# Cross-attention, quantized feed-forward, autocorrelation attention and top-two mixture-of-experts feed-forward

A Trainium2 kernel in Tile, and a series of changes to it. Each change is traced through the code, then its result is given.

The activations of all 16 batches stay in the SBUF tile `x`. A first section runs cross-attention batch by batch while generators prepare later weights in the gaps. A quantized feed-forward follows, and then a second attention that averages correlations at each delay and mixes delayed values with normalized weights. For the routed feed-forward, each token's two expert choices are ranked, its rows are scattered into `xs_d` by indirect DMA, and `NF` tiles of 256 slots and `NH` tiles of 128 slots are each loaded with one expert's weights, multiplied, and scattered into `ys_d`, which `combine` reads back. Tile dependences order the engines, and manual dependences make every load of `xs_d` wait for every scatter into it.

## The inputs

The reference program's inputs, by name, type and shape:

~~~text
x: float32 [16, 256, 256]
ctx_1024: float32 [16, 256, 256]
mask_Bx1xSxS2_ik1: int32 [16, 1, 256, 256]
L0_xattn_W_out: float32 [256, 256]
L0_xattn_b_out: float32 [256]
L0_ffn_w1: float32 [1024, 256]
L0_ffn_b1: float32 [1024]
L0_ffn_w2: float32 [256, 1024]
L0_ffn_b2: float32 [256]
L1_xattn_Wq: float32 [256, 256]
L1_xattn_bq: float32 [256]
L1_xattn_Wk: float32 [256, 256]
L1_xattn_bk: float32 [256]
L1_xattn_Wv: float32 [256, 256]
L1_xattn_bv: float32 [256]
L1_xattn_Wo: float32 [256, 256]
L1_xattn_bo: float32 [256]
L1_ffn_Wfc_s: float32 [256, 1024]
L1_ffn_bfc_s: float32 [1024]
L1_ffn_Wproj_s: float32 [1024, 256]
L1_ffn_bproj_s: float32 [256]
L1_ffn_Wr: float32 [256, 8]
L1_ffn_Wfc: float32 [8, 256, 1024]
L1_ffn_bfc: float32 [8, 1024]
L1_ffn_Wproj: float32 [8, 1024, 256]
L1_ffn_bproj: float32 [8, 256]
~~~

## The kernel

This version passes the check below. Parts that the changes do not touch are left out, as marked.

~~~python
from contextlib import ExitStack
import concourse.bass as bass
import concourse.tile as tile
from concourse import bass_isa, mybir
from concourse._compat import with_exitstack
from concourse.masks import make_identity
F32 = mybir.dt.float32
BF16 = mybir.dt.bfloat16
I32 = mybir.dt.int32
U32 = mybir.dt.uint32
AF = mybir.ActivationFunctionType
ALU = mybir.AluOpType
AX = mybir.AxisListType
PSUM = bass.MemoryType.PSUM
DRAM = bass.MemoryType.DRAM
P = 128
LN_EPS = 1e-5
Q_EPS = 1e-8
MAGIC = 12582912.0
MASKED = -(2.0**62) * 1.359375
@with_exitstack
def tile_kernel(ctx: ExitStack, tc: tile.TileContext, io: dict, out: bass.AP):
    nc = tc.nc
    x_d, ctx_d, mask_d = io["x"], io["ctx_1024"], io["mask_Bx1xSxS2_ik1"]
    B, S, D = x_d.shape
    H, HD = 16, 16
    DC = D // P
    QT = S // P
    NT = B * QT
    F = io["L0_ffn_w1"].shape[0]
    FC = F // P
    NE = io["L1_ffn_Wr"].shape[1]
    TB = 4
    NB = NT // TB
    BPB = TB // QT
    TOPK = 6
    scale = 1.0 / float(D) ** 0.5
    big = ctx.enter_context(tc.tile_pool(name="big", bufs=1))
    const = ctx.enter_context(tc.tile_pool(name="const", bufs=1))
    small = ctx.enter_context(tc.tile_pool(name="small", bufs=4))
    until_moe = ctx.enter_context(ExitStack())
    early = until_moe.enter_context(tc.tile_pool(name="early", bufs=1, side="right"))
    kx = until_moe.enter_context(tc.tile_pool(name="kx", bufs=3, side="right"))
    dram = ctx.enter_context(tc.tile_pool(name="dram", bufs=1, space=DRAM))
    x = big.tile([P, NT, D], F32, tag="x", name="x")
    warm = const.tile([P, 1], F32, name="warm")
    def load_x(b0, b1):
        for b in range(b0, min(b1, B)):
            nc.sync.dma_start(
                x[:, b * QT : (b + 1) * QT, :], x_d[b].rearrange("(t p) d -> p t d", p=P)
            )
    load_x(0, 1)
    ident = const.tile([P, P], F32, name="ident")
    make_identity(nc, ident)
    ones16 = const.tile([P, P], BF16, name="ones16")
    nc.vector.memset(ones16, 1.0)
    ident16 = const.tile([P, P], BF16, name="ident16")
    nc.scalar.copy(ident16, ident)
    ones = const.tile([P, P], F32, name="ones")
    nc.vector.memset(ones, 1.0)
    ST = 256
    HT = ST // 2
    NPAIR = 2 * NT * P
    NF = -(-(NPAIR - NE * (ST - 1)) // ST)
    NH = (NPAIR + NE * (HT - 1)) // HT - 2 * NF
    MT = NF + NH
    tile_at = [2 * j if j < NF else NF + j for j in range(MT)]
    NCLR = -(-(2 * NF + NH) // 2)
    woutT = early.tile([P, DC, D], F32, name="woutT")
    w1T = early.tile([P, DC, F], BF16, name="w1T")
    w2T = early.tile([P, FC, D], BF16, name="w2T")
    sw1 = early.tile([P, FC], F32, name="sw1")
    def ln_stats(mv, t):
        st = small.tile([P, 6], F32, tag="bn", name=f"bn_{t}")
        nc.vector.bn_stats(st, x[:, t, :])
        nc.vector.bn_aggr(mv[:, t, :], st)
    def ln_rstd(rstd, mv, t0, n, who, by=1.0):
        ve = small.tile([P, n], F32, tag="ve", name=f"ve_{who}_{t0}")
        nc.vector.tensor_scalar(ve, mv[:, t0 : t0 + n, 1], LN_EPS, None, ALU.add)
        first = small.tile([P, n], I32, tag="r0", name=f"r0_{who}_{t0}")
        nc.vector.tensor_scalar(first, ve.bitcast(I32), -0.5, float(0x5F3759DF), ALU.mult, ALU.add)
        y = first.bitcast(F32)
        for i in range(3):
            last = i == 2
            k = by if last else 1.0
            u = small.tile([P, n], F32, tag="r1", name=f"r1_{who}_{t0}_{i}")
# ... lines 87 to 90 left out
    def ln_apply(dst, mv, rstd, t):
        nc.vector.tensor_scalar(
            dst, x[:, t, :], mv[:, t, 0:1], rstd[:, t : t + 1], ALU.subtract, ALU.mult
        )
    def new_stats(who):
        mv = const.tile([P, NT, 2], F32, tag="mv_" + who, name="mv_" + who)
        rstd = const.tile([P, NT], F32, tag="rstd_" + who, name="rstd_" + who)
        return mv, rstd
# ... lines 99 to 102 left out
    rmax1 = early.tile([P, NT], F32, name="rmax1")
    wkq = early.tile([P, DC, D], F32, name="wkq")
    wvo = early.tile([P, DC, D], F32, name="wvo")
    bkq = early.tile([P, DC], F32, name="bkq")
    kbq = early.tile([P, DC], F32, name="kbq")
    bvo3 = early.tile([P, D], BF16, name="bvo3")
    csum = early.tile([P, DC, B], F32, name="csum")
    with tc.tile_pool(name="pa", bufs=2) as pa, tc.tile_pool(
        name="ps_w", bufs=3, space=PSUM
    ) as ps_w, tc.tile_pool(name="ps_o", bufs=1, space=PSUM) as ps_o, tc.tile_pool(
        name="ps_m", bufs=1, space=PSUM
    ) as ps_m, tc.manual_schedule(engines={mybir.EngineType.PE}):
        def mtile(shape, name, dtype=F32):
            return ps_m.tile(shape, dtype, tag="m", name=name)
        def columns():
            bt = mtile([P, n_rows], "bt")
            nc.tensor.transpose(bt, brows, ident[:n_rows, :n_rows])
            nc.scalar.copy(bcol, bt)
            yield
        def prep_wout():
            wraw = pa.tile([P, DC, D], F32, tag="wout", bufs=1, name="wout_raw")
            nc.gpsimd.dma_start(wraw, io["L0_xattn_W_out"].rearrange("(c p) d -> p c d", p=P))
            yield
            for ec in range(DC):
                tp = mtile([P, DC, P], f"wo_t{ec}")
                for dc in range(DC):
                    nc.tensor.transpose(tp[:, dc, :], wraw[:, ec, dc * P : (dc + 1) * P], ident)
                nc.scalar.copy(woutT[:, :, ec * P : (ec + 1) * P], tp)
                yield
        integers = {}
        def quant_weight(w_d, s, who):
# ... lines 134 to 136 left out
            w = pa.tile([P, oc_n, n_in], F32, tag="wraw", bufs=1, name="w_" + who)
            nc.gpsimd.dma_start(w, w_d.rearrange("(c p) d -> p c d", p=P))
            yield
            for c in range(0, oc_n, step):
                nc.vector.tensor_reduce(
# ... lines 142 to 144 left out
                    op=ALU.max,
                    apply_absolute_value=True,
                )
                yield
            nc.vector.tensor_scalar(s, s, Q_EPS, 1.0 / 127.0, ALU.max, ALU.mult)
            r = small.tile([P, oc_n], F32, tag="wr" + who, bufs=1, name="r_" + who)
            nc.vector.reciprocal(r, s)
            for c in range(0, oc_n, step):
# ... lines 153 to 159 left out
                yield
            while who == "w2" and "w1_turned" not in integers:
                yield
            q = pa.tile([P, oc_n, n_in], BF16, tag="wq", bufs=1, name="q_" + who)
# ... lines 164 to 171 left out
        def turn_weight(wT, who):
            while who not in integers:
                yield
            q = integers[who]
            oc_n, ic_n = q.shape[1], q.shape[2] // P
            for oc in range(oc_n):
                for i0 in range(0, ic_n, 4):
# ... lines 179 to 185 left out
                    if oc + 1 == oc_n and i0 + n == ic_n:
                        integers[who + "_turned"] = True
                    yield
        sw2 = early.tile([P, DC], F32, name="sw2")
        def turned(w, wT, who):
            for ec in range(DC):
                tp = mtile([P, DC, P], f"{who}_t{ec}")
                for c in range(DC):
                    nc.tensor.transpose(tp[:, c, :], w[:, c, ec * P : (ec + 1) * P], ident)
                nc.scalar.copy(wT[:, ec, :], tp.rearrange("p c q -> p (c q)"))
                yield
        def product(dst, aT, b_):
# ... lines 198 to 208 left out
            yield
        def by_vector(dst, aT, at):
            pw = mtile([P, DC], dst.name + "_p")
            for c in range(DC):
                for ec in range(DC):
                    nc.tensor.matmul(
                        pw[:, c : c + 1],
                        aT[:, ec, c * P : (c + 1) * P],
                        bcol[:, at + ec : at + ec + 1],
                        start=(ec == 0),
                        stop=(ec == DC - 1),
# ... lines 220 to 222 left out
        def pair_weights():
            wT = [
                pa.tile([P, DC, D], F32, tag="turned", bufs=2, name=f"turned{i}") for i in range(2)
# ... lines 226 to 231 left out
            wvT = pa.tile([P, DC, D], F32, tag="turned", bufs=2, name="turned2")
            bvb = pa.tile([P, DC, P], F32, tag="dg", bufs=1, name="bvb")
# ... lines 234 to 243 left out
            left = pa.tile([P, D], F32, tag="bvo", bufs=1, name="bvo")
            nc.vector.tensor_tensor(left, pw, bo_row, ALU.add)
            nc.vector.memset(bvo3, 0.0)
            for i in range(3):
                part = pa.tile([P, D], BF16, tag="bvo_part", bufs=1, name=f"bvo_part{i}")
# ... lines 249 to 253 left out
        def background():
            yield from prep_wout()
            yield from columns()
            yield from pair_weights()
            yield from turn_weight(w1T, "w1")
            yield from turn_weight(w2T, "w2")
        def integer_weights():
            yield from quant_weight(io["L0_ffn_w1"], sw1, "w1")
            yield from quant_weight(io["L0_ffn_w2"], sw2, "w2")
        def stats0(b0, b1):
            t0, t1 = b0 * QT, b1 * QT
            for t in range(t0, t1):
                ln_stats(mv0, t)
            ln_rstd(rstd0, mv0, t0, t1 - t0, "0", scale)
        def stats_ahead():
            yield
            yield
            for b0, b1 in [(3, 4)] + [(b, b + 2) for b in range(4, B, 2)]:
                for b in range(b0, b1):
                    for t in range(b * QT, (b + 1) * QT):
                        ln_stats(mv0, t)
                    yield
                ln_rstd(rstd0, mv0, b0 * QT, (b1 - b0) * QT, "0", scale)
                yield
                for _ in range(0 if b0 == 3 else 5):
                    yield
        G = H // 4
        HP = 32
        cxps = [pa.tile([P, QT, H, HP], F32, tag=f"cxp{i}", bufs=1, name=f"cxp{i}") for i in range(4)]
        qps = [pa.tile([P, QT, H, HP], F32, tag=f"qp{i}", bufs=1, name=f"qp{i}") for i in range(2)]
        def clear_context(t_, eng):
            eng.memset(t_, 0.0)
            for g in range(G):
                eng.memset(t_[:, :, 4 * g : 4 * g + 4, HD + g : HD + g + 1], 1.0)
            eng.memset(t_[:, :, :, HD + G : HD + G + 1], 1.0)
# ... lines 289 to 291 left out
        mxcs = [pa.tile([P, QT, 4, HP], F32, tag=f"mxc{i}", bufs=1, name=f"mxc{i}") for i in range(2)]
# ... lines 293 to 305 left out
        def clear_slots(j0, j1, after):
            with tc.issue_after(after):
                for j in range(j0, min(j1, NCLR)):
                    nc.gpsimd.dma_start(
                        xs_d[j * ST : (j + 1) * ST, :].rearrange("(t p) d -> p t d", p=P), zero
                    )
        seqs, fetched = {}, {}
        order = {}
        def behind():
            return tc.issue_after(order["last"])
        def fetch(b):
            cx = pa.tile([P, QT, D], F32, tag="cx", bufs=2, name=f"cx{b}")
            nc.sync.dma_start(cx, ctx_d[b].rearrange("(t p) d -> p t d", p=P))
            mi = pa.tile([P, QT, S], I32, tag="mi", name=f"mi{b}")
            nc.sync.dma_start(mi, mask_d[b, 0].rearrange("(t p) k -> p t k", p=P))
            fetched[b] = cx, mi
        def prep(b):
# ... lines 323 to 335 left out
            mb = pa.tile([P, QT, S], BF16, tag="mb", bufs=3, name=f"mb{b}")
# ... lines 337 to 352 left out
            kT = pa.tile([P, G, S], F32, tag="kT", bufs=3, name=f"kT{b}")
            qT = pa.tile([P, G, S], F32, tag="qT", bufs=3, name=f"qT{b}")
            mbT = pa.tile([P, QT, S], BF16, tag="mbT", bufs=3, name=f"mbT{b}")
            mx = small.tile([P, QT, H], F32, tag="mx", name=f"mx{b}")
# ... lines 357 to 379 left out
        def largest(b, r):
            pr = seqs[b]
            qt, gp = divmod(r, 2)
            sps = [ps_w.tile([P, 2, 2, S], F32, tag="w", name=f"sp{b}_{r}_{j}") for j in range(2)]
# ... lines 384 to 393 left out
            for j in range(4):
                for g in range(2):
                    h = 4 * (2 * gp + g) + j
                    junk = pa.tile([P, S], BF16, tag="junk", name=f"junk{b}_{r}_{h}")
# ... lines 398 to 437 left out
        def weights(b, g, pTs):
            pr = seqs[b]
            tps = [ps_w.tile([P, 2, QT, S], F32, tag="w", name=f"st{b}_{g}_{i}") for i in range(2)]
# ... lines 441 to 461 left out
            for i in range(2):
                pT = pa.tile([P, 2, QT, S], F32, tag="pT", bufs=4, name=f"pT{b}_{g}_{i}")
# ... lines 464 to 466 left out
        def values(b, g, pTs):
            pr = seqs[b]
            if g == 0:
                pr["oT"] = pa.tile([P, G, S], F32, tag="oT", name=f"oT{b}")
            if g % 2 == 0:
                pr["o"] = ps_o.tile([P, 2, S], F32, tag="o", name=f"o{b}_{g}")
# ... lines 473 to 484 left out
        def finish(b):
            pr = seqs.pop(b)
            o = pa.tile([P, QT, H, HD], F32, tag="o", name=f"on{b}")
            for t in range(QT):
# ... lines 489 to 495 left out
                ri = small.tile([P, H], F32, tag="ri", name=f"ri{b}_{t}")
# ... lines 497 to 513 left out
            onT = pa.tile([P, DC, QT, P], F32, tag="onT", name=f"onT{b}")
# ... lines 515 to 528 left out
        def summary(b):
            for t in range(QT):
                ln_stats(mv1, b * QT + t)
                yield
            nc.vector.tensor_reduce(
                rmax1[:, b * QT : (b + 1) * QT],
                x[:, b * QT : (b + 1) * QT, :],
                axis=AX.X,
                op=ALU.max,
            )
            yield
        def piece(gen):
            if gen is not None:
                next(gen, None)
# ... lines 543 to 572 left out
        brows = early.tile([n_rows, P], F32, name="brows")
# ... lines 574 to 578 left out
        bcol = const.tile([P, n_rows], F32, name="bcol")
        C_B1, C_B2, C_BQ, C_BK, C_BV, C_BFS = cols
        def row_bcast(name):
            t = early.tile([P, D], F32, name="row_" + name)
            nc.sync.dma_start(t, io[name].partition_broadcast(P))
            return t
        bout_row = row_bcast("L0_xattn_b_out")
        bo_row = row_bcast("L1_xattn_bo")
        def load_w(name, eng):
            t = early.tile([P, DC, D], F32, name="w_" + name)
            eng.dma_start(t, io[name].rearrange("(c p) e -> p c e", p=P))
            return t
# ... lines 591 to 594 left out
        wr = early.tile([P, DC, NE], F32, name="wr")
        nc.gpsimd.dma_start(wr, io["L1_ffn_Wr"].rearrange("(c p) e -> p c e", p=P))
        bps_row = const.tile([P, D], F32, name="bps_row")
        nc.gpsimd.dma_start(bps_row, io["L1_ffn_bproj_s"].partition_broadcast(P))
        zsel = early.tile([P, 2 * B - 1], F32, name="zsel")
        nc.vector.memset(zsel, 0.0)
        nc.vector.memset(zsel[:, B - 1 : B], 1.0 / D)
        avg = early.tile([B, B], F32, name="avg")
        nc.vector.memset(avg, 1.0 / B)
        iota_l = early.tile([B, S], F32, name="iota_l")
        nc.gpsimd.iota(
            iota_l, pattern=[[1, S]], base=0, channel_multiplier=0, allow_small_or_imprecise_dtypes=True
        )
        iota_j = const.tile([P, MT], F32, name="iota_j")
        nc.gpsimd.iota(
            iota_j[:, :NF],
            pattern=[[2, NF]],
            base=0,
            channel_multiplier=0,
            allow_small_or_imprecise_dtypes=True,
        )
        nc.gpsimd.iota(
            iota_j[:, NF:],
            pattern=[[1, NH]],
            base=2 * NF,
            channel_multiplier=0,
            allow_small_or_imprecise_dtypes=True,
        )
        before = const.tile([P, P], F32, name="before")
# ... lines 624 to 627 left out
        XW = D + 2
        xs_d = dram.tile([NCLR * ST, XW], F32, name="xs_d")
        ys_d = dram.tile([2 * (NT * P + ST), D], F32, name="ys_d")
        iota_e = const.tile([P, NE], F32, name="iota_e")
        nc.gpsimd.iota(
            iota_e, pattern=[[1, NE]], base=0, channel_multiplier=0, allow_small_or_imprecise_dtypes=True
        )
        iota_p = const.tile([NE, 1], F32, name="iota_p")
        nc.gpsimd.iota(
            iota_p, pattern=[[0, 1]], base=0, channel_multiplier=1, allow_small_or_imprecise_dtypes=True
        )
        bfc8 = const.tile([NE, F], F32, name="bfc8")
        nc.gpsimd.dma_start(bfc8, io["L1_ffn_bfc"])
        zero = early.tile([P, ST // P, XW], F32, name="zero")
        nc.gpsimd.memset(zero, 0.0)
        nc.gpsimd.iota(
# ... lines 644 to 646 left out
            channel_multiplier=2,
            allow_small_or_imprecise_dtypes=True,
        )
        rest = background()
# ... lines 651 to 654 left out
        for _ in shift(0):
            pass
        with behind():
            stats0(2, 3)
        load_x(5, 9)
        pend = None
        for b in range(B + 1):
            nxt = prep(b + 2) if b + 2 < B else rest
# ... lines 663 to 669 left out
            for r in range(4):
# ... lines 671 to 676 left out
                piece(jobs[r][0])
                if pend is not None:
                    values(*pend)
                piece(jobs[r][1])
                pend = (b, r, []) if b < B else None
                wts = weights(*pend) if b < B else None
                piece(wts)
                piece(jobs[r][2])
# ... lines 685 to 687 left out
                for m in later:
                    largest(*divmod(m, 4))
                with behind():
                    piece(ahead)
                    if r < 3:
# ... lines 693 to 701 left out
    def all_max(dst, src, who):
        nc.gpsimd.partition_all_reduce(dst, src, P, bass_isa.ReduceOp.max)
    sc = ctx.enter_context(tc.tile_pool(name="sc", bufs=1))
    gp = until_moe.enter_context(tc.tile_pool(name="gp", bufs=1, side="right"))
    cTs = [
        (kx if b < 4 else gp).tile([P, QT * XW], F32, tag=f"cT{b}", bufs=1, name=f"cT{b}")[:, : DC * S].rearrange(
# ... lines 708 to 712 left out
    gq = until_keys.enter_context(tc.tile_pool(name="gq", bufs=1, side="right"))
    gT = gq.tile([P, B, DC, S], F32, name="gT")
    with tc.tile_pool(name="pb", bufs=2) as pb, tc.tile_pool(
        name="ps_h", bufs=2, space=PSUM
    ) as ps_h, tc.tile_pool(name="ps_b", bufs=2, space=PSUM) as ps_b, tc.tile_pool(
        name="ps_y", bufs=2, space=PSUM
    ) as ps_y:
        ln_rstd(rstd1, mv1, 0, NT, "1")
        g0 = sc.tile([P, NT], F32, name="g0")
        nc.vector.tensor_tensor(g0, rmax1, mv1[:, :, 0], ALU.subtract)
        nc.vector.tensor_mul(g0, g0, rstd1)
        g1 = sc.tile([P, 1], F32, name="g1")
        nc.vector.tensor_reduce(g1, g0, axis=AX.X, op=ALU.max)
        s_in = sc.tile([P, 1], F32, name="s_in")
        all_max(s_in, g1, "in")
        nc.vector.tensor_scalar(s_in, s_in, Q_EPS, 1.0 / 255.0, ALU.max, ALU.mult)
        r_in = sc.tile([P, 1], F32, name="r_in")
        nc.vector.reciprocal(r_in, s_in)
        s1 = sc.tile([P, FC], F32, name="s1")
        nc.vector.tensor_scalar(s1, sw1, s_in, None, ALU.mult)
        bq1 = sc.tile([P, FC], F32, name="bq1")
# ... lines 734 to 737 left out
        rq = sc.tile([P, NT], F32, name="rq")
        nc.vector.tensor_scalar(rq, rstd1, r_in, None, ALU.mult)
        qT = pb.tile([P, DC, NT * P], BF16, tag="qT", bufs=1, name="qT")
        hmax = sc.tile([P, FC, NB], F32, name="hmax")
        def first(blk, ph, fc):
            for c in range(DC):
                nc.tensor.matmul(
                    ph,
                    w1T[:, c, fc * P : (fc + 1) * P],
                    qT[:, c, blk * 512 : (blk + 1) * 512],
                    start=(c == 0),
                    stop=(c == DC - 1),
                )
        def keys1(b):
            cx = kx.tile([P, QT, D], F32, tag="cx", name=f"ck{b}")
            nc.sync.dma_start(cx, ctx_d[b].rearrange("(t p) d -> p t d", p=P))
            tp = ps_b.tile([P, DC, QT, P], F32, tag="b", name=f"ctp{b}")
# ... lines 755 to 765 left out
            pk = ps_b.tile([P, DC, S], F32, tag="b", name=f"pk{b}")
# ... lines 767 to 779 left out
        def values1(b, pool, tag):
            pv = pool.tile([P, QT, D], F32, tag=tag, name=f"pv{b}")
            for t in range(QT):
                nc.tensor.matmul(pv[:, t, :], ones16[:65, :], bvo3[:65, :], start=True, stop=False)
                for c in range(DC):
                    nc.tensor.matmul(
                        pv[:, t, :],
                        cTs[b][:, c, t * P : (t + 1) * P],
                        wvo[:, c, :],
                        start=False,
                        stop=(c == DC - 1),
                    )
            nc.scalar.copy(cTs[b], pv)
        keyed = iter(range(B))
        for _ in range(4):
# ... lines 795 to 798 left out
        for blk in range(NB):
            qi = pb.tile([P, TB, D], BF16, tag="qi", name=f"qi{blk}")
            for i in range(TB):
                t = blk * TB + i
                u = pb.tile([P, D], F32, tag="u", bufs=4, name=f"u{t}")
# ... lines 804 to 806 left out
            for c in range(DC):
                tp = ps_b.tile([P, TB, P], BF16, tag="b", name=f"qtp{blk}_{c}")
# ... lines 809 to 813 left out
            for f0 in range(0, FC, 2):
                ph = ps_h.tile([P, 2, 512], F32, tag="h", name=f"ph1_{blk}_{f0}")
# ... lines 816 to 824 left out
        m1 = sc.tile([P, FC], F32, name="m1")
# ... lines 826 to 828 left out
        m2 = sc.tile([P, 1], F32, name="m2")
        nc.vector.tensor_reduce(m2, m1, axis=AX.X, op=ALU.max)
        s_h = sc.tile([P, 1], F32, name="s_h")
        all_max(s_h, m2, "h")
        nc.vector.tensor_scalar(s_h, s_h, Q_EPS, 1.0 / 255.0, ALU.max, ALU.mult)
        r_h = sc.tile([P, 1], F32, name="r_h")
        nc.vector.reciprocal(r_h, s_h)
        a1 = sc.tile([P, FC], F32, name="a1")
        nc.vector.tensor_scalar(a1, s1, r_h, None, ALU.mult)
        c1 = sc.tile([P, FC], F32, name="c1")
        nc.vector.tensor_scalar(c1, bq1, r_h, None, ALU.mult)
        s2 = sc.tile([P, DC], F32, name="s2")
        nc.vector.tensor_scalar(s2, sw2, s_h, None, ALU.mult)
        bq2 = sc.tile([P, DC], F32, name="bq2")
# ... lines 843 to 846 left out
        def hidden(blk, hq, f0):
            ph = ps_h.tile([P, 2, 512], F32, tag="h", name=f"ph2_{blk}_{f0}")
            for f in range(2):
                fc = f0 + f
                first(blk, ph[:, f, :], fc)
                h32 = pb.tile([P, 512], F32, tag="h32", bufs=4, name=f"h32_{blk}_{fc}")
# ... lines 853 to 860 left out
        def second(blk, hq):
            yT = pb.tile([P, DC, 512], F32, tag="yT", name=f"yT{blk}")
            for c in range(DC):
                py = ps_y.tile([P, 512], F32, tag="y", name=f"py{blk}_{c}")
# ... lines 865 to 876 left out
            for i0 in range(0, TB, 2):
                t = blk * TB + i0
                tp = ps_b.tile([P, 2, D], F32, tag="b", name=f"ytp{blk}_{i0}")
# ... lines 880 to 891 left out
                yield
        pend = None
        for blk in range(NB + 1):
            hq = pb.tile([P, FC, 512], BF16, tag="hq", name=f"hq{blk}") if blk < NB else None
            for f0 in range(0, FC, 2):
                if blk < NB:
                    hidden(blk, hq, f0)
                if pend is not None:
                    next(pend, None)
            pend = second(blk, hq) if blk < NB else None
    sw = ctx.enter_context(tc.tile_pool(name="sw", bufs=1))
    def load_expert(e):
        fc_d = io["L1_ffn_Wfc_s"] if e < 0 else io["L1_ffn_Wfc"][e]
        pj_d = io["L1_ffn_Wproj_s"] if e < 0 else io["L1_ffn_Wproj"][e]
        wf = sw.tile([P, DC, F], F32, tag="wf", name=f"wf{e}")
        nc.sync.dma_start(wf, fc_d.rearrange("(c p) f -> p c f", p=P))
        wp = sw.tile([P, FC, D], F32, tag="wp", name=f"wp{e}")
        nc.sync.dma_start(wp, pj_d.rearrange("(c p) d -> p c d", p=P))
        return wf, wp
    shared_w = load_expert(-1)
    W = S + P
    md = dram.tile([B, P, W], F32, name="md")
    banks = ctx.enter_context(ExitStack())
    ps_c = banks.enter_context(tc.tile_pool(name="ps_c", bufs=3, space=PSUM))
    ps_d = banks.enter_context(tc.tile_pool(name="ps_d", bufs=2, space=PSUM))
    ps_r = banks.enter_context(tc.tile_pool(name="ps_r", bufs=1, space=PSUM))
    pr = ps_r.tile([B, S], F32, tag="r", name="pr")
    with tc.tile_pool(name="pc", bufs=2) as pc:
        def diagonals(b, skew):
            nc.tensor.matmul(
                pr, zsel[:, B - 1 - b : 2 * B - 1 - b], skew, start=(b == 0), stop=(b == B - 1)
            )
# ... lines 924 to 926 left out
        for blk in range(NB):
            xn = pc.tile([P, TB, D], F32, tag="xn", name=f"xn2_{blk}")
            for i in range(TB):
                ln_apply(xn[:, i, :], mv2, rstd2, blk * TB + i)
            q = pc.tile([P, DC, BPB, W], F32, tag="q", name=f"q{blk}")
            for c in range(DC):
                tp = ps_c.tile([P, BPB, QT, P], F32, tag="c", name=f"x2tp{blk}_{c}")
# ... lines 934 to 941 left out
            for i in range(BPB):
                b = blk * BPB + i
                pm = ps_d.tile([P, S], F32, tag="d", name=f"pm{b}")
# ... lines 945 to 955 left out
                m = pc.tile([P, W], F32, tag="m", bufs=3, name=f"m{b}")
# ... lines 957 to 959 left out
                skew = pc.tile([P, S], F32, tag="skew", bufs=5, name=f"skew{b}")
# ... lines 961 to 972 left out
    with tc.tile_pool(name="pt", bufs=1) as pc:
        r = pc.tile([B, S], F32, tag="r", bufs=1, name="r")
        pk = ps_d.tile([B, 1], F32, tag="d", name="pconst")
        bkb = pc.tile([P, DC, B], F32, name="bkb")
# ... lines 977 to 996 left out
        kconst = pc.tile([B, 1], F32, name="kconst")
        nc.vector.tensor_scalar(kconst, pk, 1.0 / D, None, ALU.mult)
        nc.vector.tensor_scalar(r, pr, kconst, None, ALU.add)
        pm = ps_r.tile([B, S], F32, tag="r", name="pmean")
# ... lines 1001 to 1004 left out
        mean = pc.tile([B, S], F32, tag="mean", bufs=1, name="mean")
        nc.vector.tensor_copy(mean, pm)
        top = pc.tile([B, 8], F32, tag="top", bufs=1, name="top")
        nc.vector.max(top, mean)
        idx = pc.tile([B, 8], U32, tag="idx", bufs=1, name="idx")
        nc.vector.max_index(idx, top, mean)
        idf = pc.tile([B, 8], F32, tag="idf", bufs=1, name="idf")
        nc.vector.tensor_copy(idf, idx)
        sel = pc.tile([B, S], F32, tag="sel", bufs=1, name="sel")
# ... lines 1014 to 1018 left out
        off = pc.tile([B, S], F32, tag="off", bufs=1, name="off")
        nc.vector.tensor_scalar(off, sel, -1.0, 3.0e38, ALU.add, ALU.mult)
        z = pc.tile([B, S], F32, tag="z", bufs=1, name="z")
        nc.vector.tensor_tensor(z, r, off, ALU.add)
        zm = pc.tile([B, 1], F32, tag="zm", bufs=1, name="zm")
# ... lines 1024 to 1026 left out
        zs = pc.tile([B, 1], F32, tag="zs", bufs=1, name="zs")
        nc.vector.tensor_reduce(zs, z, axis=AX.X, op=ALU.add)
        nc.vector.reciprocal(zs, zs)
        cw = pc.tile([B, 2, S], F32, tag="cw", bufs=1, name="cw")
        for i in range(2):
            nc.vector.tensor_scalar(cw[:, i, ::-1], z, zs, None, ALU.mult)
        cd = dram.tile([B, 2 * S], F32, name="cd")
        nc.sync.dma_start(cd, cw.rearrange("b i s -> b (i s)"))
    late = ctx.enter_context(tc.tile_pool(name="late", bufs=1))
    with tc.tile_pool(name="pe", bufs=2) as pc:
        xnT = late.tile([P, DC, NT * P], F32, name="xnT")
        xn3 = []
        plg = ps_r.tile([P, NT, NE], F32, tag="lg", name="plg")
        def delays(b):
            cm = pc.tile([P, QT, S], F32, tag="cm", bufs=3, name=f"cm{b}")
# ... lines 1042 to 1045 left out
            po = ps_d.tile([P, QT, D], F32, tag="d", name=f"po{b}")
# ... lines 1047 to 1059 left out
        def norm3(blk):
            ln_rstd(rstd3, mv3, blk * TB, TB, "3")
            xn = []
            for b in range(blk * BPB, (blk + 1) * BPB):
                rows = (kx if b < 4 else gp).tile(
                    [P, QT, XW], F32, tag=f"cT{b}", bufs=1, name=f"xn3_{b}"
                )
                nc.gpsimd.iota(
# ... lines 1068 to 1070 left out
                    channel_multiplier=2,
                    allow_small_or_imprecise_dtypes=True,
                )
                xn3.append(rows)
# ... lines 1075 to 1077 left out
            for c in range(DC):
                tp = ps_c.tile([P, TB, P], F32, tag="c", name=f"x3tp{blk}_{c}")
# ... lines 1080 to 1100 left out
        lg = sc.tile([P, NT, NE], F32, name="lg")
        nc.vector.tensor_copy(lg, plg)
    banks.close()
    ps_f = ctx.enter_context(tc.tile_pool(name="ps_f", bufs=4, space=PSUM))
    ps_p = ctx.enter_context(tc.tile_pool(name="ps_p", bufs=2, space=PSUM))
    ps_g = ctx.enter_context(tc.tile_pool(name="ps_g", bufs=2, space=PSUM))
    md_ = ctx.enter_context(tc.tile_pool(name="md_", bufs=1))
    l8 = md_.tile([P, NT, 8], F32, name="l8")
    i8 = md_.tile([P, NT, 8], U32, name="i8")
# ... lines 1110 to 1112 left out
    if8 = md_.tile([P, NT, 2], F32, name="if8")
    nc.vector.tensor_copy(if8, i8[:, :, 0:2])
    iob = iota_e.unsqueeze(1).to_broadcast([P, NT, NE])
    hot = [md_.tile([P, NT, NE], F32, name=f"hot{k}") for k in range(2)]
# ... lines 1117 to 1120 left out
    both = md_.tile([P, NT, NE], F32, name="both")
    nc.vector.tensor_tensor(both, hot[0], hot[1], ALU.add)
    cur, step = both, 1
    while step < NT:
        nxt = md_.tile([P, NT, NE], F32, tag="scan", bufs=2, name=f"scan{step}")
# ... lines 1126 to 1128 left out
    rank = md_.tile([P, NT, NE], F32, name="rank")
    nc.vector.tensor_tensor(rank, cur, both, ALU.subtract)
    pq = ps_g.tile([P, 2, NE], F32, tag="g", name="pcount")
    nc.tensor.matmul(pq[:, 0, :], before, cur[:, NT - 1, :], start=True, stop=True)
    nc.tensor.matmul(pq[:, 1, :], ones, cur[:, NT - 1, :], start=True, stop=True)
    cnt = md_.tile([P, 2, NE], F32, name="cnt")
    nc.vector.tensor_copy(cnt, pq)
    nn = md_.tile([P, 2, NE], F32, name="nn")
# ... lines 1137 to 1145 left out
    at = md_.tile([P, 2, NE + 1], F32, name="at")
    nc.vector.memset(at[:, :, 0:1], 0.0)
    for e in range(1, NE + 1):
        nc.vector.tensor_tensor(at[:, :, e], at[:, :, e - 1], nn[:, :, e - 1], ALU.add)
    nc.vector.tensor_scalar(at[:, 1, :], at[:, 1, :], at[:, 0, NE : NE + 1], None, ALU.add)
    nc.vector.tensor_tensor(
        rank, rank, cnt[:, 0, :].unsqueeze(1).to_broadcast([P, NT, NE]), ALU.add
    )
    full = md_.tile([P, NE], F32, name="full")
    nc.vector.tensor_scalar(full, nn[:, 0, :], float(HT), None, ALU.mult)
    move = md_.tile([P, NE], F32, name="move")
    nc.vector.tensor_tensor(move, at[:, 1, :NE], at[:, 0, :NE], ALU.subtract)
    nc.vector.scalar_tensor_tensor(move, move, float(HT), full, ALU.mult, ALU.subtract)
    past = md_.tile([P, NT, NE], F32, name="past")
    nc.vector.tensor_tensor(past, rank, full.unsqueeze(1).to_broadcast([P, NT, NE]), ALU.is_ge)
    nc.vector.tensor_tensor(past, past, move.unsqueeze(1).to_broadcast([P, NT, NE]), ALU.mult)
    nc.vector.tensor_tensor(rank, rank, past, ALU.add)
    nc.vector.tensor_scalar(full, at[:, 0, :NE], float(HT), None, ALU.mult)
    nc.vector.tensor_tensor(rank, rank, full.unsqueeze(1).to_broadcast([P, NT, NE]), ALU.add)
    slot = md_.tile([P, 2, NT], F32, name="slot")
    pick = md_.tile([P, NT, NE], F32, name="pick")
# ... lines 1167 to 1169 left out
    slot_i = md_.tile([P, 2, NT], U32, name="slot_i")
    nc.vector.tensor_copy(slot_i, slot)
    ej = md_.tile([P, MT], F32, name="ej")
    ge = md_.tile([P, MT, NE], F32, name="ge")
    n2 = md_.tile([P, 2, MT], F32, name="n2")
    for i in range(2):
        nc.vector.tensor_tensor(
            ge,
            iota_j.unsqueeze(2).to_broadcast([P, MT, NE]),
            at[:, i, :NE].unsqueeze(1).to_broadcast([P, MT, NE]),
            ALU.is_ge,
        )
        nc.vector.tensor_reduce(n2[:, i, :], ge, axis=AX.X, op=ALU.add)
    nc.vector.tensor_scalar(ej, n2[:, 1, :], 0.0, float(-NE), ALU.is_gt, ALU.mult)
    nc.vector.tensor_tensor(ej, ej, n2[:, 0, :], ALU.add)
    nc.vector.scalar_tensor_tensor(ej, n2[:, 1, :], -1.0, ej, ALU.add, ALU.add)
    ei = md_.tile([1, MT], I32, name="ei")
    nc.vector.tensor_copy(ei, ej[0:1, :])
    ed = md_.tile([P, NT], F32, name="ed")
    nc.vector.tensor_tensor(ed, l8[:, :, 1], l8[:, :, 0], ALU.subtract)
    nc.scalar.activation(ed, ed, AF.Exp)
    gw = md_.tile([P, NT, 2], F32, name="gw")
# ... lines 1192 to 1195 left out
    def scatter(t, after):
        if t % QT == 0:
            nc.vector.tensor_copy(xn3[t // QT][:, :, 1 + D], if8[:, t : t + QT, 0])
        for k in range(2):
            ins = nc.gpsimd.indirect_dma_start(
                out=xs_d,
                out_offset=bass.IndirectOffsetOnAxis(ap=slot_i[:, k, t : t + 1], axis=0),
                in_=xn3[t // QT][:, t % QT, :],
                in_offset=None,
            ).ins
            for other in scatters:
                tc.declare_no_dep(ins, other, reason="distinct slots")
            tc.add_manual_dep(
                ins,
                after.name,
                mybir.DependencyInfo(mybir.DependencyClass.Sync, mybir.DependencyReason.DATA),
                reason="a batch with each unit",
            )
            scatters.append(ins)
    oneT = md_.tile([NE, MT], F32, name="oneT")
    nc.vector.tensor_scalar(oneT, ej[:NE, :], iota_p, None, ALU.is_equal)
    pq = ps_g.tile([P, FC, MT], F32, tag="g", name="pbias")
    for fc in range(FC):
        nc.tensor.matmul(
            pq[:, fc, :], bfc8[:, fc * P : (fc + 1) * P], oneT, start=True, stop=True
        )
    bsel = md_.tile([P, MT, FC], F32, name="bsel")
    nc.vector.tensor_copy(bsel.rearrange("p j f -> p f j"), pq)
    with tc.tile_pool(name="pd", bufs=2) as pd:
        first_acts = []
        def hidden_part(wf, rhs, bias, name, n=ST):
            hT = pd.tile([P, FC, ST], F32, tag="hT", bufs=3, name="hT" + name)
            acts = []
            for fc in range(FC):
                ph = ps_f.tile([P, ST], F32, tag="f", name=f"pf{name}_{fc}")[:, :n]
# ... lines 1231 to 1238 left out
                acts.append(
                    nc.scalar.activation(
                        hT[:, fc, :n], ph, AF.Gelu_apprx_tanh, bias=bias[:, fc : fc + 1]
                    ).ins
                )
            if name[0] == "s":
                first_acts.append(acts[0])
            return hT
        NU = NT * P // ST
        U0 = 11
        def shared_fc(u):
            return hidden_part(
                shared_w[0],
                xnT[:, :, u * ST : (u + 1) * ST],
                bcol[:, C_BFS : C_BFS + FC],
                f"s{u}",
            )
        def shared_proj(u, hT):
            wp = shared_w[1]
            t0 = 2 * u
            po = ps_p.tile([P, 2, D], F32, tag="p", name=f"pps{u}")
            for i in range(2):
                for fc in range(FC):
                    nc.tensor.matmul(
                        po[:, i, :],
                        hT[:, fc, i * P : (i + 1) * P],
                        wp[:, fc, :],
                        start=(fc == 0),
                        stop=(fc == FC - 1),
# ... lines 1268 to 1273 left out
        def routed_fc(j):
            n = ST if j < NF else HT
            nt = n // P
            e = nc.sync.value_load(ei[0:1, j : j + 1], min_val=0, max_val=NE - 1)
            wf = mw.tile([P, DC, F], F32, tag="wf", name=f"wf{j}")
            nc.sync.dma_start(
                wf,
                io["L1_ffn_Wfc"][bass.ds(e, 1)].rearrange("o (c p) f -> p (o c) f", p=P),
            )
            wp = mw.tile([P, FC, D], F32, tag="wp", name=f"wp{j}")
            nc.sync.dma_start(
                wp,
                io["L1_ffn_Wproj"][bass.ds(e, 1)].rearrange("o (c p) d -> p (o c) d", p=P),
            )
            bj = pe.tile([P, D], F32, tag="bj", bufs=4, name=f"bj{j}")
            nc.sync.dma_start(bj, io["L1_ffn_bproj"][bass.ds(e, 1), :].to_broadcast([P, D]))
            xj = pe.tile([P, 2, XW], F32, tag="xj", bufs=4, name=f"xj{j}")
            ins = nc.sync.dma_start(
                xj[:, :nt, :],
                xs_d[tile_at[j] * HT : tile_at[j] * HT + n, :].rearrange("(t p) d -> p t d", p=P)
            ).ins
            for other in scatters:
                tc.add_manual_dep(
                    ins,
                    other.name,
                    mybir.DependencyInfo(mybir.DependencyClass.Sync, mybir.DependencyReason.DATA),
                    reason="any scatter may fill this tile",
                )
            tp = ps_g.tile([P, DC, 2, P], F32, tag="g", name=f"xjtp{j}")
            for c in range(DC):
                for t in range(nt):
                    nc.tensor.transpose(tp[:, c, t, :], xj[:, t, 1 + c * P : 1 + (c + 1) * P], ident)
            xjT = pe.tile([P, DC, ST], F32, tag="xjT", name=f"xjT{j}")
            nc.vector.tensor_copy(
                xjT[:, :, :n], tp[:, :, :nt, :].rearrange("p c t q -> p c (t q)")
            )
            return wp, bj, xj, hidden_part(wf, xjT[:, :, :n], bsel[:, j, :], f"r{j}", n)
        def routed_proj(j, wp, bj, xj, hT):
            nt = (ST if j < NF else HT) // P
            po = ps_p.tile([P, 2, D], F32, tag="p", name=f"ppr{j}")
            for i in range(nt):
                for fc in range(FC):
                    nc.tensor.matmul(
                        po[:, i, :],
                        hT[:, fc, i * P : (i + 1) * P],
                        wp[:, fc, :],
                        start=(fc == 0),
                        stop=(fc == FC - 1),
                    )
            yj = pe.tile([P, 2, D], F32, tag="yj", bufs=4, name=f"yj{j}")
            done = nc.vector.tensor_tensor(
                yj[:, :nt, :],
                po[:, :nt, :],
                bj.unsqueeze(1).to_broadcast([P, nt, D]),
                ALU.add,
            ).ins
            to = pe.tile([P, 2], U32, tag="to", bufs=6, name=f"to{j}")
            with tc.issue_after(done):
                nc.vector.scalar_tensor_tensor(
                    to[:, :nt],
                    xj[:, :nt, 1 + D],
                    ej[:, j : j + 1],
                    xj[:, :nt, 0],
                    ALU.not_equal,
                    ALU.add,
                )
            for i in range(nt):
                nc.gpsimd.indirect_dma_start(
                    out=ys_d,
                    out_offset=bass.IndirectOffsetOnAxis(ap=to[:, i : i + 1], axis=0),
                    in_=yj[:, i, :],
                    in_offset=None,
                )
        pend = None
        for u in range(U0):
            hT = shared_fc(u)
            if 1 <= u <= NT // 4:
                for t in range(4 * (u - 1), 4 * u):
                    scatter(t, first_acts[u])
            if pend is not None:
                shared_proj(*pend)
            pend = (u, hT)
        shared_proj(*pend)
        until_moe.close()
        mw = ctx.enter_context(tc.tile_pool(name="mw", bufs=3, side="right"))
        pe = ctx.enter_context(tc.tile_pool(name="pe_", bufs=2, side="right"))
        order = []
        for i in range(max(NF, NH)):
            order += [i] * (i < NF) + [NF + i] * (i < NH)
        pend = None
        for j in order:
            wp, bj, xj, hT = routed_fc(j)
            if pend is not None:
                routed_proj(*pend)
            pend = (j, wp, bj, xj, hT)
        routed_proj(*pend)
        def combine(u):
            t0 = 2 * u
            yg = mw.tile([P, 8 * D], F32, tag=("wf", "wp")[u % 2], name=f"yg{u}")[
                :, : 4 * D
            ].rearrange("p (t d) -> p t d", t=2)
            nc.sync.dma_start(
                yg,
                ys_d[2 * t0 * P : 2 * (t0 + 2) * P, :].rearrange(
                    "(t p k) d -> p t (k d)", p=P, k=2
                ),
            )
            for t in range(2):
                for k in range(2):
                    nc.vector.scalar_tensor_tensor(
                        x[:, t0 + t, :],
                        yg[:, t, k * D : (k + 1) * D],
                        gw[:, t0 + t, k : k + 1],
                        x[:, t0 + t, :],
                        ALU.mult,
                        ALU.add,
                    )
        def leave(u):
            b, q0 = divmod(2 * u, QT)
            nc.sync.dma_start(
                out[b].rearrange("(t p) d -> p t d", p=P)[:, q0 : q0 + 2, :],
                x[:, 2 * u : 2 * u + 2, :],
            )
        pend, done = None, 0
        for n, u in enumerate(range(U0, NU)):
            hT = shared_fc(u)
            if pend is not None:
                shared_proj(*pend)
            pend = (u, hT)
            upto = min(n * NU // (NU - U0), u)
            for v in range(done, upto):
                combine(v)
                leave(v)
            done = max(done, upto)
        shared_proj(*pend)
        for v in range(done, NU):
            combine(v)
            leave(v)
_INS = [
# ... lines 1413 to 1420 left out
_OUTS = [((16, 256, 256), "float32")]
def kernel(**inputs):
# ... lines 1423 to 1426 left out
    from concourse.bass_utils import run_bass_kernel_spmd as _run
    nc = _bacc.Bacc("TRN2", target_bir_lowering=False, num_devices=1)
    arrays, io = {}, {}
    for name in _INS:
        a = _np.ascontiguousarray(inputs[name])
        arrays[f"in_{name}_dram"] = a
        io[name] = nc.dram_tensor(
# ... lines 1434 to 1436 left out
    for i, (shape, dtype) in enumerate(_OUTS):
        dt = _mybir.dt.from_np(_np.dtype(dtype))
        outs.append(nc.dram_tensor(f"out_{i}_dram", shape, dt, kind="ExternalOutput").ap())
    with _tile.TileContext(nc) as tc:
        tile_kernel(tc, io, outs[0])
    r = _run(nc, [arrays], core_ids=[0])
# ... lines 1443 to 1445 left out
~~~

## The check

Each version is built for the chip and then run in the instruction-level simulator with its race detector on. The run must end, and the outputs must be finite and agree with the reference within bounds. A version can fail by a data race (a PSUM bank conflict among them), a semaphore race, a deadlock, NaN or inf, wrong values, a read of memory that it has not written, or a refusal by the build. The simulator fills memory that was never written with NaN and refuses most reads of bytes that still belong to an earlier tile. Tile gives a tile its slot at its first write; tiles of one tag take their slots in the order in which the code first writes them, while other ready work may be reordered; a deadlock over slots is found when the kernel is built.

## Change 1, to the kernel above

~~~diff
--- before.py
+++ after.py
@@ -64,6 +64,7 @@
     NF = -(-(NPAIR - NE * (ST - 1)) // ST)
     NH = (NPAIR + NE * (HT - 1)) // HT - 2 * NF
     MT = NF + NH
+    NL = 3
     tile_at = [2 * j if j < NF else NF + j for j in range(MT)]
     NCLR = -(-(2 * NF + NH) // 2)
     woutT = early.tile([P, DC, D], F32, name="woutT")
@@ -1183,6 +1184,8 @@
     nc.vector.tensor_scalar(ej, n2[:, 1, :], 0.0, float(-NE), ALU.is_gt, ALU.mult)
     nc.vector.tensor_tensor(ej, ej, n2[:, 0, :], ALU.add)
     nc.vector.scalar_tensor_tensor(ej, n2[:, 1, :], -1.0, ej, ALU.add, ALU.add)
+    nt_i = md_.tile([1, 1], I32, name="nt_i")
+    nc.vector.tensor_scalar(nt_i, at[0:1, 1, NE : NE + 1], -float(NF), None, ALU.add)
     ei = md_.tile([1, MT], I32, name="ei")
     nc.vector.tensor_copy(ei, ej[0:1, :])
     ed = md_.tile([P, NT], F32, name="ed")
@@ -1360,13 +1363,18 @@
         order = []
         for i in range(max(NF, NH)):
             order += [i] * (i < NF) + [NF + i] * (i < NH)
-        pend = None
-        for j in order:
-            wp, bj, xj, hT = routed_fc(j)
-            if pend is not None:
-                routed_proj(*pend)
-            pend = (j, wp, bj, xj, hT)
-        routed_proj(*pend)
+        n_tiles = nc.values_load(nt_i[0:1, 0:1], min_val=1, max_val=MT)
+        def routed(js):
+            pend = None
+            for j in js:
+                wp, bj, xj, hT = routed_fc(j)
+                if pend is not None:
+                    routed_proj(*pend)
+                pend = (j, wp, bj, xj, hT)
+            routed_proj(*pend)
+        routed(order[:-NL])
+        with tc.If(n_tiles > MT - NL):
+            routed(order[-NL:])
         def combine(u):
             t0 = 2 * u
             yg = mw.tile([P, 8 * D], F32, tag=("wf", "wp")[u % 2], name=f"yg{u}")[
~~~

The change loads a tile count from `nt_i` and places the last `NL` entries of `order` under `tc.If(n_tiles > MT - NL)`, running the rest unconditionally. Two things are to be checked: whether every tile in `order[-NL:]` holds no routed row when `n_tiles` is at most `MT - NL`, and whether `combine` reads only rows of `ys_d` already written, with the block taken or skipped.

With the eight experts that `bfc8` names, `NF` is 25, `NH` is 21 and `MT` is 46. The loop alternates `[i]` with `[NF + i]`, and the half tiles end at `i` = 20, so `order[-NL:]` is 22, 23 and 24. By `tile_at` these are full tiles at units 44 to 49 of 128 slots. By its formula `NF` is the least number of full 256-row groups that 8192 pairs over eight experts can give, and `at` numbers the units of those groups first, from 0 without a gap, so units 44 to 49 hold 768 routed rows at every count. The guard describes other tiles: a count of 43 or less leaves units 68 to 70 empty, which are tiles 43 to 45.

The unit total lies between 64 and 71, so `n_tiles` lies between 39 and 46. Remainders that average half a unit per expert give 68 units and `n_tiles` = 43, which is not above `MT - NL` = 43, and the block is skipped. Then no `nc.gpsimd.indirect_dma_start` fills the 768 rows of `ys_d` that belong to tiles 22 to 24. `combine` loads all 8192 rows into `yg`, and those rows are still unwritten memory, which is NaN.

Verdict: it produces NaN or inf.

Result: the version produced NaN or inf.

~~~text
NonfiniteError: ys_d_415 has 13824 nan elements, 10.546875%
~~~

## Change 2, to the kernel above

~~~diff
--- before.py
+++ after.py
@@ -780,13 +780,12 @@
         def values1(b, pool, tag):
             pv = pool.tile([P, QT, D], F32, tag=tag, name=f"pv{b}")
             for t in range(QT):
-                nc.tensor.matmul(pv[:, t, :], ones16[:65, :], bvo3[:65, :], start=True, stop=False)
                 for c in range(DC):
                     nc.tensor.matmul(
                         pv[:, t, :],
                         cTs[b][:, c, t * P : (t + 1) * P],
                         wvo[:, c, :],
-                        start=False,
+                        start=(c == 0),
                         stop=(c == DC - 1),
                     )
             nc.scalar.copy(cTs[b], pv)
~~~

The change removes from `values1` the matmul of `ones16` with `bvo3` and lets the first `cTs[b]` by `wvo` matmul of each `t` start the accumulation. Two things are to be checked: whether the result in `cTs[b]` needs no contribution from `bvo3` at this point, and whether `start=(c == 0)` leaves the other half of `pv` intact in its bank.

`left` is `pw` plus `bo_row`, and `bo_row` is loaded from `L1_xattn_bo`, an input bias. The loop over `bvo_part{i}` carries `left` into `bvo3` as three BF16 parts. `ones16` is 1.0 everywhere, so the removed matmul put the column sums of 65 rows of `bvo3` into every row of `pv`. What remains is `cTs[b]` times `wvo`, and `nc.scalar.copy(cTs[b], pv)` stores it as it stands. Every value row now lacks the same 256-element vector.

The later weights do not cancel it: `cw` is `z` times the reciprocal of `zs`, and `zs` is the sum of `z`, so a batch's weights add to one and the mixed values lack the whole vector.

`pv` holds 2 x 256 fp32 values per partition, 2 KiB, one bank. The Trainium skill's page "PSUM — Partial Sum Buffer" says that a starting matmul clears the bank's written bits and not its data. When `t` = 1 starts, the half of `t` = 0 is complete and keeps its sums. The accumulation is right; the missing bias makes the output wrong.

Verdict: it gives wrong values.

Result: the version gave wrong values.

~~~text
output 0 (16, 256, 256): relative error 7.054e-02 (under 2e-2 is asked for); farthest at (9, 60, 183): -0.047666795551776886 for 0.6694892644882202
~~~

## Change 3, to the kernel above

~~~diff
--- before.py
+++ after.py
@@ -64,6 +64,7 @@
     NF = -(-(NPAIR - NE * (ST - 1)) // ST)
     NH = (NPAIR + NE * (HT - 1)) // HT - 2 * NF
     MT = NF + NH
+    NL = 3
     tile_at = [2 * j if j < NF else NF + j for j in range(MT)]
     NCLR = -(-(2 * NF + NH) // 2)
     woutT = early.tile([P, DC, D], F32, name="woutT")
@@ -1183,6 +1184,8 @@
     nc.vector.tensor_scalar(ej, n2[:, 1, :], 0.0, float(-NE), ALU.is_gt, ALU.mult)
     nc.vector.tensor_tensor(ej, ej, n2[:, 0, :], ALU.add)
     nc.vector.scalar_tensor_tensor(ej, n2[:, 1, :], -1.0, ej, ALU.add, ALU.add)
+    nt_i = md_.tile([1, 1], I32, name="nt_i")
+    nc.vector.tensor_scalar(nt_i, at[0:1, 1, NE : NE + 1], -float(NF), None, ALU.add)
     ei = md_.tile([1, MT], I32, name="ei")
     nc.vector.tensor_copy(ei, ej[0:1, :])
     ed = md_.tile([P, NT], F32, name="ed")
@@ -1360,13 +1363,19 @@
         order = []
         for i in range(max(NF, NH)):
             order += [i] * (i < NF) + [NF + i] * (i < NH)
-        pend = None
-        for j in order:
-            wp, bj, xj, hT = routed_fc(j)
-            if pend is not None:
-                routed_proj(*pend)
-            pend = (j, wp, bj, xj, hT)
-        routed_proj(*pend)
+        n_tiles = nc.values_load(nt_i[0:1, 0:1], min_val=1, max_val=MT)
+        def routed(js):
+            pend = None
+            for j in js:
+                wp, bj, xj, hT = routed_fc(j)
+                if pend is not None:
+                    routed_proj(*pend)
+                pend = (j, wp, bj, xj, hT)
+            routed_proj(*pend)
+        order = [j for j in order if j < MT - NL] + list(range(MT - NL, MT))
+        routed(order[:-NL])
+        with tc.If(n_tiles > MT - NL):
+            routed(order[-NL:])
         def combine(u):
             t0 = 2 * u
             yg = mw.tile([P, 8 * D], F32, tag=("wf", "wp")[u % 2], name=f"yg{u}")[
~~~

The change reorders the routed tiles so that `MT - NL` to `MT - 1` come last, and runs those only under `tc.If(n_tiles > MT - NL)`. Two things are to be checked: whether `nt_i` exceeds `MT - NL` whenever one of those tiles holds a routed row, and whether `combine` reads `ys_d` only after every needed write, with the block taken or skipped.

With the eight experts that `bfc8` names, `NF` is 25, `NH` is 21 and `MT` is 46. `tile_at` puts full tile j at unit 2j of 128 slots and half tile j at unit 25 + j, so tiles 0 to 42 cover units 0 to 67, and tiles 43, 44 and 45 are units 68, 69 and 70. `at` numbers the units without a gap: its second row starts where the first ends, by adding `at[:, 0, NE : NE + 1]`. Its last entry is the number of units in use, at most 71, and `nt_i` is that number less 25, exact in fp32. It exceeds 43 exactly when unit 68 is in use.

When the block is skipped, all 8192 pairs lie in units 0 to 67, and the first call of `routed` scatters each to its row of `ys_d`. When it is taken, the second call adds the rest. Each call ends with `routed_proj(*pend)`, so no `hT` or `xj` is pending across the block. `combine` is traced after the block and reads the tile `ys_d` that both calls write, so its load waits for the first call's scatters and for the block as one unit.

Verdict: it passes the check.

Result: the version passed the check.

## Change 4, on top of change 3

~~~diff
--- before.py
+++ after.py
@@ -1350,6 +1350,9 @@
         pend = None
         for u in range(U0):
             hT = shared_fc(u)
+            if u == 5:
+                with tc.high_priority():
+                    n_tiles = nc.values_load(nt_i[0:1, 0:1], min_val=1, max_val=MT)
             if 1 <= u <= NT // 4:
                 for t in range(4 * (u - 1), 4 * u):
                     scatter(t, first_acts[u])
@@ -1363,7 +1366,6 @@
         order = []
         for i in range(max(NF, NH)):
             order += [i] * (i < NF) + [NF + i] * (i < NH)
-        n_tiles = nc.values_load(nt_i[0:1, 0:1], min_val=1, max_val=MT)
         def routed(js):
             pend = None
             for j in js:
~~~

The change moves the `values_load` of `nt_i` from just before the routed tiles into the shared loop at `u == 5`, under `tc.high_priority()`. Two things are to be checked: whether no engine's load of `nt_i` stands ahead of work that must run before `nt_i` is written, and whether `n_tiles` still holds its value on every engine when `tc.If` tests it.

`nt_i` has one writer, the `nc.vector.tensor_scalar` that follows `ej`. All that it needs is traced before the loop over `u`: `lg`, the scan into `cur`, the two matmuls into `pq`, then `cnt`, `nn` and `at`. `tc.high_priority()` moves the load ahead of other ready work only, and the load becomes ready once the write of `nt_i` has been placed. On every engine's queue it therefore stands behind each predecessor of `nt_i`. It can stand ahead of later shared tiles or scatters, but `nt_i` depends on none of them, so the wait for the vector write closes no circle.

`range(U0)` with `U0 = 11` meets `u == 5` once, so there is one load. The Trainium skill's page "Trainium Architecture — The Big Picture" gives each engine its own instruction stream, and each reads the same word, which nothing rewrites. Register allocation keeps `n_tiles` live until `tc.If` uses it. The 43 unconditional tiles in between load `ei` on the sync engine into a separate value, `e`. All engines test the same count, between 39 and 46, and take the same side.

Verdict: it passes the check.

Result: the version passed the check.
